# A change to a kernel

A Trainium2 kernel in raw Bass. Each change is traced through the code before it is run; then its result is given, and at the end why.

## The inputs

From the reference program:

~~~python
kernel_name = 'mk_seq_preln_d1_jaxref_r4_5c19c4'
~~~

The reference program's inputs, by name, type and shape:

~~~text
L0_attn_x: float32 [16, 512, 512]
L0_attn_Wq: float32 [256, 512]
L0_attn_Wk: float32 [256, 512]
L0_attn_Wv: float32 [512, 512]
L0_attn_Wog: float32 [512, 512]
L0_attn_Wig: float32 [8, 512]
L0_attn_big: float32 [8]
L0_attn_Wfg: float32 [8, 512]
L0_attn_bfg: float32 [8]
L0_attn_gamma: float32 [8, 64]
L0_attn_Wout: float32 [512, 512]
L0_ffn_w1: float32 [2048, 512]
L0_ffn_b1: float32 [2048]
L0_ffn_w2: float32 [512, 2048]
L0_ffn_b2: float32 [512]
~~~

## The kernel

This version passes the check below. Parts that the changes do not touch are left out, as marked.

~~~python
from contextlib import ExitStack
import concourse.bass as bass
from concourse import mybir
F32 = mybir.dt.float32
F16 = mybir.dt.float16
I32 = mybir.dt.int32
ALU = mybir.AluOpType
ACT = mybir.ActivationFunctionType
AX = mybir.AxisListType
RMAX = bass.bass_isa.ReduceOp.max
RADD = bass.bass_isa.ReduceOp.add
P = 128
# ... lines 13 to 16 left out
X_SCALE = 2.0 ** 11
# ... lines 18 to 20 left out
HI, LO = 0, 1
def at(b, per, k):
    return b * per + k
class Chain:
    def __init__(self, b, per):
        self.b, self.per, self.n = b, per, 0
    def next(self):
        self.n += 1
        assert self.n <= self.per, self.n
        return at(self.b, self.per, self.n)
DVE_L, DVE_A = 3, 6 + 4 + 4 * 5 + 4 + 2
POOL_A = 4
def block_program(nc, x, Wq, Wk, Wv, Wog, Wig, big, Wfg, bfg, gamma, Wout, w1, b1, w2, b2, out):
    B, S, D = x.shape
    QK, DV_ALL = Wq.shape[0], Wv.shape[0]
    NH, DHV = gamma.shape
    DQ = QK // NH
    FF = w1.shape[0]
    T = S // P
    KD = D // P
    NF = FF // P
# ... lines 42 to 44 left out
    GATE_F = 32
    GROWS = GATE_F + NH
    ROW_C, ROW_EM, ROW_G = range(3)
    STACK = 2 * 32 + NH
    UNITS = FF * D // (P * D)
    LATE = S - P
    G_V, G_QK, G_O, G_OUT = range(4)
    C_V, C_QK, C_O, C_OUT = (g * D for g in range(4))
    W_GATE, W_V, W_QK, W_O, W_OUT, W_GELU, GAMMA = range(7)
    EARLY, LATER = slice(W_GATE, W_QK), slice(W_QK, GAMMA)
    assert (T, KD, HG, QK, DV_ALL) == (4, 4, 2, 256, D)
# ... lines 56 to 62 stand in the diff
    U_T2 = -KD
    PF_USES = NF + T
    U_GT, U_U, U_H = 0, 1, T
# ... lines 66 to 68 left out
    with ExitStack() as ctx:
        def sb(name, shape, dt=F32):
            return ctx.enter_context(nc.sbuf_tensor(name, shape, dt))
        def pb(name):
            return ctx.enter_context(nc.psum_tensor(name, [P, 2, 512], F32))
        def sem(name):
            return ctx.enter_context(nc.semaphore(name))
        wT = sb("wT", [P, 2, KD, 4 * D], F16)
        wgT = sb("wgT", [P, KD, 2, P // 2], F16)
        w1T = sb("w1T", [P, KD, FF], F16)
        w2T = sb("w2T", [P, NF, D], F16)
        b1c = sb("b1c", [P, NF])
        b2r = sb("b2r", [P, D])
        gate_bias = sb("gate_bias", [GROWS, 1])
# ... lines 83 to 90 left out
        floor2 = sb("floor2", [P, 6])
        wscale = sb("wscale", [P, 6])
        winv = sb("winv", [P, 6])
# ... lines 94 to 101 stand in the diff
        xT = sb("xT", [P, 2, T, KD, P], F16)
        hoT = sb("hoT", [P, T, 2, KD, P], F16)
        x2T = sb("x2T", [P, 2, T, KD, P], F16)
# ... lines 105 to 109 left out
        sig = sb("sig", [P, T, D])
        dec = sb("dec", [P, NH, S])
# ... lines 112 to 114 left out
        gT = sb("gT", [P, 2, NF, S], F16)
        stack = sb("stack", [STACK, S])
        gtok = sb("gtok", [P, T, 3, NH])
# ... lines 118 to 123 stand in the diff
        cent = [kT[:, i, :] for i in range(2)]
        head_parts = [qT[:, i, :].bitcast(F16).rearrange("p (a d) -> p a d", a=2) for i in range(2)]
        square = ktok[:, 0:2, :]
# ... lines 127 to 129 left out
        def qst(b):
            return xres[:, :, :].bitcast(F16).rearrange("p t (a s) -> p (t a) s", s=S) if isinstance(b, int) and b == 0 \
                else gT[:, HI, NF - NH:NF, :]
        parts1, parts2 = (gT[:, LO, n * NF // 2:(n + 1) * NF // 2, :].rearrange("p (a t) d -> p a t d", a=2) for n in (1, 0))
        rows = gT[:, :, :, :].bitcast(F32).rearrange("p a n s -> p (a n s)").rearrange("p (n s) -> p n s", s=D)
        pa, pf, ps, ph = pb("pa"), pb("pf"), pb("ps"), pb("ph")
# ... lines 136 to 141 stand in the diff
        s_dchain = sem("s_dchain")
        s_sums = sem("s_sums")
        s_peak = sem("s_peak")
# ... lines 145 to 150 left out
        s_wfree = [sem(f"s_wfree{n}") for n in range(4)]
        s_abs = sem("s_abs")
        s_asum = sem("s_asum")
        s_allsum = sem("s_allsum")
        s_thr = sem("s_thr")
        s_low = [sem("s_low_pool"), sem("s_low_dve")]
        s_tern = sem("s_tern")
        s_ufill = sem("s_ufill")
        s_sign = sem("s_sign")
        s_low2, s_tern2 = sem("s_low2"), sem("s_tern2")
# ... lines 161 to 171 left out
        pf_free = [sem("pf_free0"), sem("pf_free1")]
# ... lines 173 to 216 left out
        PF_W1, PF_W2 = UNITS // 4, UNITS // 2
# ... lines 218 to 230 left out
        def by_tile(bank):
            return bank.rearrange("p (t c) -> p t c", c=P)
# ... lines 233 to 238 left out
        wbank = [ps[:, 0, :], ps[:, 1, :], pf[:, 0, :], pf[:, 1, :]]
        USES_V, USE_GATE, USES_QK, USES_O, USES_OUT = range(4), 4, range(5, 9), range(9, 13), range(13, 17)
        def group_rows(g):
# ... lines 242 to 249 stand in the diff
            return x2T[:, LO, u % 4, :, :].rearrange("p k c -> p (k c)")
        def pair_bank(q):
            return pf[:, q % 2, :].bitcast(F16).rearrange("p (u k c) -> p u k c", u=2, c=P)
        def load_w1(engine, n):
            engine.dma_start(rows[:, 4 * n:4 * n + 4, :],
                             w1.rearrange("(n p) d -> p n d", p=P)[:, 4 * n:4 * n + 4, :]).then_inc(s_w12[0][n], 16)
        block = ctx.enter_context(nc.Block())
        @block.sync
        def _(sp):
            sp.dma_start(xin[:, :, :], x[0].rearrange("(t p) d -> p t d", p=P)).then_inc(x_loaded, 16)
            for g, parts in enumerate(((Wv,), (Wq, Wk), (Wog,), (Wout,))):
                n = 0
                for w in parts:
                    k = w.shape[0] // P
                    sp.dma_start(group_rows(g)[:, n:n + k, :], w.rearrange("(n p) d -> p n d", p=P)).then_inc(s_wload[g], 16)
                    n += k
                if g == G_V:
                    sp.wait_ge(s_const, 1)
                    sp.dma_start(th[0:NH, :], Wig).then_inc(s_wload[4], 16)
                    sp.dma_start(th[GATE_F:GROWS, :], Wfg).then_inc(s_wload[4], 16)
                    sp.dma_start(gate_bias[0:NH, :], big.unsqueeze(1)).then_inc(s_bias, 16)
                    sp.dma_start(gate_bias[GATE_F:GROWS, :], bfg.unsqueeze(1)).then_inc(s_bias, 16)
            sp.dma_start(gcol[:, :], gamma.rearrange("h v -> (h v)").rearrange("(k p) -> p k", p=P),
                         allow_slow_non_contiguous=True).then_inc(s_small, 16)
            sp.dma_start(b1c[:, :], b1.rearrange("(n p) -> p n", p=P),
# ... lines 275 to 280 stand in the diff
                else:
                    sp.wait_ge(part2_ok, at(b - 1, 2, 2))
                sp.dma_start(xres[:, tiles, :], x[b].rearrange("(t p) d -> p t d", p=P)[:, tiles, :]
                             ).then_inc(res_last if tiles == RES_TILES[2] else res_loaded, 16)
            def gate_rows(b):
                sp.wait_ge(r_ok, at(b, 1, 1))
                sp.dma_start(gate_r[b], th[0:NH, :]).then_inc(r_stored, 16)
                sp.wait_ge(gate_act, at(b, 5, 4))
                sp.dma_start(gate_w[b], ge[:, 0:LATE]).then_inc(w_stored, 16)
                if not (isinstance(b, int) and b == 0):
                    sp.wait_ge(ph_fill, at(b, PH_USES, 0))
                sp.wait_ge(r_stored, at(b, 16, 16))
                for g in range(HG):
                    sp.dma_start(dec[:, g * H4:(g + 1) * H4, :],
                                 gate_r[b, g * H4:(g + 1) * H4, :].rearrange("h s -> (h s)").partition_broadcast(P)
                                 .rearrange("p (h s) -> p h s", s=S)).then_inc(r_loaded[g], 16)
                sp.wait_ge(w_stored, at(b, 16, 16))
# ... lines 298 to 301 left out
            def next_x(b):
                sp.dma_start(xin[:, :, :], x[b + 1].rearrange("(t p) d -> p t d", p=P)).then_inc(x_loaded, 16)
# ... lines 304 to 307 left out
            def transpose_x(b):
                sp.wait_ge(part1_ok, at(b, 1, -1))
                sp.wait_ge(pa_fill, pa_filled(b - 1, U_O + KD - 1))
# ... lines 311 to 313 left out
            def store(fb, t, wait=True):
                if wait:
                    result_ready(fb, t)
                sp.dma_start(out[fb, tok(t), :], x1b[:, t, :]).then_inc(out_stored[t], 16)
            def result_ready(fb, t):
                use = U_F2 + t
                sp.wait_ge(pf_free[use % 2], pf_done(fb, use))
            def heads_out(b, fb):
                for j in range(T):
                    if fb is not None and j < T - 1:
                        result_ready(fb, j)
                    sp.wait_ge(ho_lo[j], at(b, 1, 1))
# ... lines 326 to 334 left out
            sp.wait_ge(pa_fill, x_index(0, KD - 1) + 1)
            next_x(0)
            gate_rows(0)
            for n in range(4):
                sp.wait_ge(s_tern, 4 * (n + 1))
                sp.dma_start(rows[:, 4 * n:4 * n + 4, :],
                             w2.rearrange("(n p) (c d) -> p n c d", p=P, d=D)[:, n, :, :]).then_inc(s_w12[1][n], 16)
# ... lines 342 to 344 left out
            sp.wait_ge(pa_fill, x_index(1, KD - 1) + 1)
# ... lines 346 to 357 left out
            for t in range(T):
                sp.wait_ge(out_stored[t], 16 * B)
        @block.gpsimd
        def _(pool):
# ... lines 362 to 364 left out
            nc.gpsimd.memset(wgT[:, :, :, :], 0.0)
# ... lines 366 to 375 left out
            nc.gpsimd.affine_select(out=causal[:, :], in_=causal[:, :], compare_op=ALU.is_ge, fill=MASKED,
                                    base=0, pattern=[[1, P]], channel_multiplier=-1)
            nc.gpsimd.affine_select(out=own_head[:, :], in_=own_head[:, :], compare_op=ALU.is_ge, fill=0.0,
                                    base=0, pattern=[[-DQ, H4]], channel_multiplier=1).then_inc(s_pchain, 1)
            pool.wait_ge(s_pchain, 2)
# ... lines 381 to 389 stand in the diff
            def ternary_low():
                for u in range(0, UNITS, 2):
                    if u == 0:
# ... lines 393 to 399 stand in the diff
                        pool.wait_ge(r_loaded[n // 2], at(b, 16, 16))
                    rows_of = dec[:, 2 * n:2 * n + 2, :].rearrange("p h (t s) -> p (h t) s", s=P)
                    nc.gpsimd.tensor_tensor(rows_of, rows_of,
                                            causal[:, :].unsqueeze(1).to_broadcast([P, 2 * T, P]),
                                            ALU.add).then_inc(masked, 1)
# ... lines 405 to 415 left out
            def gated_lo(b, j):
                pool.wait_ge(ho_hi, at(b, T, j + 1))
                nc.gpsimd.tensor_tensor(head_parts[j % 2][:, LO, :], cent[j % 2], head_parts[j % 2][:, HI, :],
                                        ALU.subtract).then_inc(ho_lo[j], 1)
            def residual_bias(b, t):
# ... lines 421 to 424 left out
                nc.gpsimd.tensor_tensor(x1b[:, t, :], xres[:, t, :], b2r[:, :], ALU.add).then_inc(x1b_ok, 1)
# ... lines 426 to 429 left out
            def bounds(cols, sums, peaks, step):
# ... lines 431 to 435 left out
                nc.gpsimd.partition_all_reduce(bound[:, cols.start:last], peak[:, cols.start:last], P,
# ... lines 437 to 441 left out
            def sequence(b, ahead):
                if ahead:
                    layer_norm(b + 1)
# ... lines 445 to 456 stand in the diff
                gated_lo(b, T - 1)
                for t in range(T):
                    residual_bias(b, t)
# ... lines 460 to 465 left out
        def _(act):
            def sum_squares(g):
# ... lines 468 to 473 left out
                if g is None:
                    act.wait_ge(s_wload[4], 32)
                    nc.scalar.activation(sig[0:GROWS, 0, :], th, ACT.Square,
                                         accum_out=peak[0:GROWS, W_GATE:W_GATE + 1]).then_inc(s_sums, 1)
                else:
                    act.wait_ge(s_wload[g], 32 if g == G_QK else 16)
                    nc.scalar.activation(sig[:, :, :], group_rows(g), ACT.Square,
                                         accum_out=peak[:, W_V + g:W_V + g + 1]).then_inc(s_sums, 1)
            def weights_hi(*uses):
                for n in uses:
                    g, k = weight_use(n)
                    act.wait_ge(s_wfill, n + 1)
# ... lines 486 to 513 stand in the diff
                    nc.scalar.activation(w1T[:, :, 2 * q * P:(2 * q + 2) * P].rearrange("p k (u c) -> p u k c", c=P),
# ... lines 515 to 528 stand in the diff
                    for u in (2 * q, 2 * q + 1):
                        nc.scalar.activation(w2T[:, 4 * (u % 4):4 * (u % 4) + 4, tok(u // 4)],
                                             pf[:, u % 2, :].rearrange("p (k c) -> p k c", c=P),
                                             ACT.Sign).then_inc(pf_free[u % 2], 1)
            def split_hi(b, ks):
                for k in ks:
                    n = x_index(b, k)
                    act.wait_ge(pa_fill, n + 1)
                    nc.scalar.activation(xT[:, HI, :, k, :], by_tile(pa[:, n % 2, :]), ACT.Copy, scale=X_SCALE).then_inc(x_hi, 1)
            def tokens_hi(b):
                act.wait_ge(xn_ok, at(b, T, T))
                nc.scalar.activation(parts1[:, HI, :, :], xin[:, :, :], ACT.Copy, scale=X_SCALE).then_inc(part1_hi, 1)
            def tokens2_hi(fb, half):
                act.wait_ge(xn2_ok, at(fb, T, half.stop))
                nc.scalar.activation(parts2[:, HI, half, :], xres[:, half, :], ACT.Copy, scale=X_SCALE).then_inc(part2_hi, 1)
            def gates(b, fb):
                def between(*uses):
                    if isinstance(b, int) and b == 0:
                        weights_hi(*uses)
                act.wait_ge(pa_fill, pa_filled(b, U_GATE))
                nc.scalar.activation(th, pa[P // 2:P // 2 + GROWS, U_GATE % 2, :], ACT.Copy).then_inc(gate_lo, 1)
                act.wait_ge(pa_free[U_GATE % 2], pa_done(b, U_GATE))
                nc.scalar.activation(th, th, ACT.Tanh, bias=gate_bias[:, 0:1],
                                     scale=evac[0:GROWS, W_GATE:W_GATE + 1]).then_inc(tanh_ok, 1)
# ... lines 553 to 562 left out
                nc.scalar.activation(stack[32:32 + NH, :], gu, ACT.Exp, scale=-1.0).then_inc(gate_act, 1)
# ... lines 564 to 577 left out
            def output_gate(b, *ns):
                for n in ns:
                    use = U_O + n
                    act.wait_ge(pa_fill, pa_filled(b, use))
                    nc.scalar.activation(sig[:, n, :], pa[:, use % 2, :], ACT.Copy,
                                         scale=evac[:, W_O:W_O + 1]).then_inc(pa_free[use % 2], 1)
            def sigmoids(b):
                for n in (U_O + 2, U_O + 3):
                    act.wait_ge(pa_free[n % 2], pa_done(b, n))
                nc.scalar.activation(sig[:, :, :], sig[:, :, :], ACT.Sigmoid).then_inc(sig_ok, 1)
# ... lines 588 to 591 left out
            def keys(b, *ns):
                act.wait_ge(gate_act, at(b, 5, 5))
                for n in ns:
                    use = U_K + n
                    act.wait_ge(pa_fill, pa_filled(b, use))
                    nc.scalar.activation(kT[:, n, :], pa[:, use % 2, :], ACT.Copy,
                                         scale=evac[:, W_QK:W_QK + 1]).then_inc(pa_free[use % 2], 1)
            def queries(b, *ns):
# ... lines 600 to 602 left out
                for n in ns:
                    use = U_Q + n
                    act.wait_ge(pa_fill, pa_filled(b, use))
                    nc.scalar.activation(qT[:, n, :], pa[:, use % 2, :], ACT.Copy,
                                         scale=evac[:, W_GELU:W_GELU + 1]).then_inc(pa_free[use % 2], 1)
            def decay(b, first):
                act.wait_ge(masked, at(b, NH // 2, first // 2 + 1))
                if first == 0:
                    act.wait_ge(ph_free, at(b, PH_USES, U_GT + 1))
                for h in (first, first + 1):
                    for j in range(T):
                        last = nc.scalar.activation(dec[:, h, tok(j)], dec[:, h, tok(j)], ACT.Exp,
                                                    bias=gtok[:, j, ROW_C, h:h + 1])
                    last.then_inc(d_ok, 1)
            def split2_hi(fb, ks):
                for k in ks:
                    act.wait_ge(pf_fill, pf_filled(fb, U_T2 + k))
                    nc.scalar.activation(x2T[:, HI, :, k, :], by_tile(pf[:, (U_T2 + k) % 2, :]), ACT.Copy,
                                         scale=X_SCALE).then_inc(x2t_hi, 1)
            def gelu(fb, f):
# ... lines 623 to 628 left out
                nc.scalar.activation(g32[:, f % 2, :], pf[:, use % 2, :], ACT.Gelu, bias=b1c[:, f:f + 1],
                                     scale=1.0 / X_SCALE).then_inc(pf_free[use % 2], 1)
                act.wait_ge(pf_free[use % 2], pf_done(fb, use))
                nc.scalar.activation(gT[:, HI, f, :], g32[:, f % 2, :], ACT.Copy,
                                     scale=wscale[:, W_GELU:W_GELU + 1]).then_inc(g_hi, 1)
# ... lines 634 to 636 left out
            def gated_hi(b, j):
# ... lines 638 to 640 left out
                nc.scalar.activation(head_parts[j % 2][:, HI, :], cent[j % 2], ACT.Copy).then_inc(ho_hi, 1)
            def sequence(b, fb, ahead):
                gates(b, fb)
                run_f = fb is not None
                if run_f:
# ... lines 646 to 648 left out
                    if ahead:
                        tokens_hi(b + 1)
# ... lines 651 to 668 stand in the diff
                output_gate(b, 1)
                decay(b, 4)
                output_gate(b, 2)
                decay(b, 6)
                output_gate(b, 3)
                if run_f:
# ... lines 675 to 714 stand in the diff
            split_hi(0, range(KD))
# ... lines 716 to 721 stand in the diff
            sequence(B - 1, B - 2, False)
            split2_hi(B - 1, range(KD))
# ... lines 724 to 727 left out
        def _(dve):
            ch_setup = Chain(0, 99)
            def setup_step(ins):
                ins.then_inc(s_dchain, 1)
                dve.wait_ge(s_dchain, ch_setup.next())
            def largest():
                dve.wait_ge(s_ident, 1)
                for g in (G_O, G_OUT):
                    dve.wait_ge(s_wload[g], 16)
                    nc.vector.tensor_reduce(peak[:, W_V + g:W_V + g + 1], group_rows(g), AX.XY, ALU.max,
# ... lines 738 to 773 left out
            def weights_lo(*uses):
                for n in uses:
                    g, k = weight_use(n)
# ... lines 777 to 816 stand in the diff
                nc.vector.tensor_tensor(dif[:, :], stats[:, :, 1], stats[:, :, 4], ALU.subtract)
                nc.vector.tensor_tensor(dev[:, :], stats[:, :, 2], stats[:, :, 5], ALU.add).then_inc(order, 1)
                dve.wait_ge(order, ch.next())
                nc.vector.tensor_scalar(mean[:, :], mean[:, :], 0.5, None, ALU.mult)
                nc.vector.scalar_tensor_tensor(dif[:, :], dif[:, :], 0.25, dif[:, :], ALU.mult, ALU.mult)
                nc.vector.tensor_scalar(dev[:, :], dev[:, :], 1.0 / D, LN_EPS, ALU.mult, ALU.add).then_inc(order, 1)
                dve.wait_ge(order, ch.next())
            def norm_stats(b):
# ... lines 825 to 829 left out
                dve.wait_ge(dve_l, ch.next())
                mean_var(dve_l, ch)
                nc.vector.tensor_tensor(ve[:, :], dif[:, :], dev[:, :], ALU.add).then_inc(var1, 1)
            def norm_apply(b):
                dve.wait_ge(rstd1_ok, at(b, 1, 1))
                for t in range(T):
                    nc.vector.tensor_scalar(xin[:, t, :], xin[:, t, :], mean[:, t:t + 1], rstd[:, t:t + 1],
                                            ALU.subtract, ALU.mult).then_inc(xn_ok, 1)
            def split_lo(b, ks):
                for k in ks:
                    n = x_index(b, k)
                    dve.wait_ge(x_hi, b * KD + k + 1)
                    nc.vector.scalar_tensor_tensor(xT[:, LO, :, k, :], by_tile(pa[:, n % 2, :]), X_SCALE, xT[:, HI, :, k, :],
                                                   ALU.mult, ALU.subtract).then_inc(pa_free[n % 2], 1)
            def tokens_lo(b):
                dve.wait_ge(part1_hi, at(b, 1, -1))
                nc.vector.scalar_tensor_tensor(parts1[:, LO, :, :], xin[:, :, :], X_SCALE, parts1[:, HI, :, :],
                                               ALU.mult, ALU.subtract).then_inc(part1_ok, 1)
            def tokens2_lo(fb, half, n):
                dve.wait_ge(part2_hi, at(fb, 2, n + 1))
                nc.vector.scalar_tensor_tensor(parts2[:, LO, half, :], xres[:, half, :], X_SCALE, parts2[:, HI, half, :],
                                               ALU.mult, ALU.subtract).then_inc(part2_ok, 1)
            def gate_decay(b, ch, between):
                dve.wait_ge(gate_lo, at(b, 1, 1))
                nc.vector.tensor_tensor(th, pa[0:GROWS, U_GATE % 2, :], th, ALU.add).then_inc(pa_free[U_GATE % 2], 1)
                dve.wait_ge(tanh_ok, at(b, 1, 1))
                nc.vector.tensor_scalar(ge, th[GATE_F:GROWS, :], CAP, None, ALU.mult).then_inc(dve_a, 1)
                dve.wait_ge(dve_a, ch.next())
# ... lines 858 to 979 left out
            def residual(b, t, ch):
# ... lines 981 to 991 left out
                if t == T - 1:
                    mean_var(dve_a, ch)
                    nc.vector.tensor_tensor(ve[:, :], dif[:, :], dev[:, :], ALU.add).then_inc(var2, 1)
            def norm2_apply(fb, tiles):
                dve.wait_ge(rstd2_ok, at(fb, 1, 1))
                for t in tiles:
                    dve.wait_ge(x1b_ok, at(fb, T, t + 1))
                    nc.vector.tensor_scalar(xres[:, t, :], xres[:, t, :], mean[:, t:t + 1], rstd[:, t:t + 1],
                                            ALU.subtract, ALU.mult).then_inc(xn2_ok, 1)
            def split2_lo(fb, ks):
                for k in ks:
                    use = U_T2 + k
                    dve.wait_ge(x2t_hi, k + 1)
                    nc.vector.scalar_tensor_tensor(x2T[:, LO, :, k, :], by_tile(pf[:, use % 2, :]), X_SCALE, x2T[:, HI, :, k, :],
                                                   ALU.mult, ALU.subtract).then_inc(pf_free[use % 2], 1)
            def gelu_lo(fb, f, after_parts=None):
# ... lines 1008 to 1010 left out
                nc.vector.scalar_tensor_tensor(gT[:, LO, f, :], g32[:, f % 2, :], wscale[:, W_GELU:W_GELU + 1],
                                               gT[:, HI, f, :], ALU.mult, ALU.subtract).then_inc(gs_ok, 1)
            def result(fb, t):
# ... lines 1014 to 1016 left out
                nc.vector.scalar_tensor_tensor(x1b[:, t, :], pf[:, use % 2, :], winv[:, W_GELU:W_GELU + 1], x1b[:, t, :],
                                               ALU.mult, ALU.add).then_inc(pf_free[use % 2], 1)
            def sequence(b, fb, ahead):
                ca = Chain(b, DVE_A)
                run_f = fb is not None
# ... lines 1022 to 1025 left out
                if run_f:
                    for n, half in enumerate(HALVES):
                        tokens2_lo(fb, half, n)
                else:
                    weights_lo(*USES_O[0:2])
                if ahead:
                    norm_apply(b + 1)
                if not run_f:
                    weights_lo(*USES_O[2:4])
                split_parts(b, ca, U_K, kT[:, :, :])
                for h in range(H4):
                    stack_heads(kst, (HI, HI, LO, LO), h, k_ok)
                    if h == 1:
                        keys_first(b)
# ... lines 1040 to 1046 stand in the diff
                dve.wait_ge(kq_ok, at(b, H4, H4))
                if run_f and ahead:
                    tokens_lo(b + 1)
                def hidden(*fs):
                    if run_f:
# ... lines 1052 to 1054 left out
                for n in range(NH):
                    if not run_f:
                        ternary(2 * n, 2 * n + 1)
                    weigh(b, n)
                    hidden(2 + n)
# ... lines 1060 to 1100 stand in the diff
                assert ca.n == DVE_A, ca.n
            norm_stats(0)
            norm_apply(0)
            bounds(EARLY, 1)
            split_lo(0, (0, 1))
            scales(EARLY, 1)
            split_lo(0, (2, 3))
            weights_lo(*USES_V)
            weights_lo(USE_GATE)
# ... lines 1110 to 1117 left out
            split2_lo(B - 1, range(KD))
# ... lines 1119 to 1122 left out
        @block.tensor
        def _(pe):
            PARTS = ((HI, HI), (HI, LO), (LO, HI))
# ... lines 1126 to 1132 stand in the diff
                        pe.wait_ge(s_wload[4], 32)
# ... lines 1134 to 1140 stand in the diff
                        else:
                            last = nc.tensor.transpose(bank[:, i * GROWS:(i + 1) * GROWS], th[:, tok(i)],
                                                       ident[0:GROWS, 0:GROWS])
# ... lines 1144 to 1150 stand in the diff
                    pe.wait_ge(pf_free[q % 2], q // 2)
                for i in range(2):
                    for k in range(KD):
                        last = nc.tensor.transpose(pair_bank(q)[:, i, k, :], tern(2 * q + i)[:, tok(k)], ident16[:, :])
                last.then_inc(s_ufill, 1)
            def ternary2_transpose(q):
                pe.wait_ge(s_sign, q + 1)
                pe.wait_ge(s_tern2, q + 1)
                for n in range(2):
                    pe.wait_ge(pf_free[n], PF_W1 + q)
                for k in range(KD):
                    nc.tensor.matmul(pf[:, 0, tok(k)], tern(2 * q)[:, tok(k)], ident16[:, :], start=True, stop=False)
                    nc.tensor.matmul(pf[:, 0, tok(k)], low(2 * q)[:, tok(k)], ident16[:, :], start=False, stop=True)
                    last = nc.tensor.matmul(pf[:, 1, tok(k)], tern(2 * q + 1)[:, tok(k)], ident16[:, :], start=True, stop=True)
                last.then_inc(s_ufill2, 1)
# ... lines 1166 to 1170 left out
            def take_pf(fb, use):
                pe.wait_ge(pf_free[use % 2], pf_taken(fb, use))
# ... lines 1173 to 1176 left out
            def transposes(b, ks):
                for k in ks:
                    n = x_index(b, k)
                    bank = pa[:, n % 2, :]
                    if n >= 2:
                        pe.wait_ge(pa_free[n % 2], n // 2)
                    for t in range(T):
                        if k == 0:
                            pe.wait_ge(xn_ok, at(b, T, t + 1))
                        last = nc.tensor.transpose(bank[:, tok(t)], xin[:, t, tok(k)], ident[:, :])
                    last.then_inc(pa_fill, 1)
# ... lines 1188 to 1193 left out
            def gates(b):
                bank = take_pa(b, U_GATE)
# ... lines 1196 to 1201 left out
            def features(b, use, col):
                bank = take_pa(b, use)
# ... lines 1204 to 1208 left out
            def tokens(b, use, src, col):
                bank = take_pa(b, use)
# ... lines 1211 to 1275 left out
            def project(b, t):
                pe.wait_ge(hoT_loaded[t], at(b, 16, 16))
                tokens(b, U_Y + t, hoT[:, t, :, :, :], C_OUT)
            def transposes2(fb, ks):
                for k in ks:
                    bank = take_pf(fb, U_T2 + k)
# ... lines 1282 to 1286 left out
            def up(fb, f):
                bank = take_pf(fb, U_F1 + f)
# ... lines 1289 to 1297 left out
            def down(fb, t, fs):
                bank = take_pf(fb, U_F2 + t) if fs[0] == 0 else pf[:, (U_F2 + t) % 2, :]
# ... lines 1300 to 1307 left out
            FIRST, SECOND, ALL = range(NF // 2), range(NF // 2, NF), range(NF)
            QUARTER = [range(NF // 4 * i, NF // 4 * (i + 1)) for i in range(4)]
            def sequence(b, fb, ahead):
# ... lines 1311 to 1314 left out
                def model(t, fs):
                    if fb is not None:
                        down(fb, t, fs)
                first = fb is None
                def prepare(*uses):
                    if first:
                        weights(*uses)
# ... lines 1322 to 1339 left out
                if first:
                    weights_ready(*USES_O)
# ... lines 1342 to 1348 left out
                for n in range(NH):
                    if n != 1:
                        scores(b, max(n, 1))
# ... lines 1352 to 1400 stand in the diff
                if ahead:
                    x_ready(b + 1)
            weights(*USES_V)
            transposes(0, range(KD))
            weights(USE_GATE)
# ... lines 1406 to 1410 left out
            transposes2(B - 1, range(KD))
# ... lines 1412 to 1431 left out
~~~

## The check

Each version is built for the chip and then run in the instruction-level simulator with its race detector on. The run must end, and the outputs must be finite and agree with the reference within bounds. A version can fail by a data race, a semaphore race, a deadlock, NaN or inf, wrong values, a read of memory that it has not written, or a refusal by the build. The simulator fills memory that was never written with NaN and refuses most reads of bytes that still belong to an earlier tile.

## Change 1, to the kernel above

~~~diff
--- before.py
+++ after.py
@@ -56,7 +56,7 @@
     HEADS = [g * H4 + h for h in range(H4) for g in range(HG)]
     U_GATE, U_V, U_K, U_Q, U_O, U_KLAST = 0, 1, 5, 7, 9, 13
     U_Y = 14
-    X_PAIRS = (U_Y + 1, U_Y + 2)
+    X_PAIRS = (U_Y, U_Y + 1)
     PA_USES = U_Y + T
     PS_USES = (1 + NH // 2, NH // 2)
     U_F1, U_F2 = 0, NF
@@ -94,8 +94,8 @@
         gcol = sb("gcol", [P, KD])
         split_scale = sb("split_scale", [P, 2])
         evac = sb("evac", [P, 6])
-        asum = sb("asum", [P, UNITS // 2])
-        thr = sb("thr", [P, 4])
+        asum1, asum2 = sb("asum1", [P, UNITS // 2]), sb("asum2", [P, KD])
+        w12 = sb("w12", [P, 4, 2])
         xin = sb("xin", [P, T, D])
         xres = sb("xres", [P, T, D])
         x1b = sb("x1b", [P, T, D])
@@ -118,6 +118,7 @@
         stats = sb("stats", [P, T, 6])
         mean, dif, dev, ve, rstd = (sb(n, [P, T]) for n in ("mean", "dif", "dev", "ve", "rstd"))
         den, hsum, hvar, hinv = (sb(n, [P, NH]) for n in ("den", "hsum", "hvar", "hinv"))
+        asums, totals, thr, nthr = (w12[:, i, :] for i in range(4))
         gu, gl = g32[0:NH, 0, :], g32[0:NH, 1, :]
         gi, gf = kT[0:NH, 0, :], kT[0:NH, 1, :]
         th, ge = qT[0:GROWS, 0, :], qT[0:NH, 1, :]
@@ -136,6 +137,7 @@
         s_wload = [sem(f"s_wload{g}") for g in range(5)]
         s_bias, s_small = sem("s_bias"), sem("s_small")
         s_w12 = [[sem(f"s_w{w}load{n}") for n in range(4)] for w in (1, 2)]
+        s_w2early = [sem(f"s_w2early{n}") for n in range(4)]
         s_const = sem("s_const")
         s_ident = sem("s_ident")
         s_pchain = sem("s_pchain")
@@ -242,8 +244,13 @@
             return x1b[:, :, :] if g == G_OUT else rows[:, 4 * g:4 * g + 4, :]
         def weight_use(n):
             return (None, None) if n == USE_GATE else divmod(n - (n > USE_GATE), KD)
-        def w_read(n):
-            return n // 4 + 1
+        def w_bank(n):
+            return n % 2 if n in USES_OUT else n % 4
+        def w_taken(n):
+            return sum(w_bank(m) == w_bank(n) for m in range(n))
+        def early_w2(n):
+            return (dec[:, 0:T, :], dec[:, T:2 * T, :], xres[:, :, :],
+                    x2T[:, :, :, :, :].bitcast(F32).rearrange("p a t k c -> p (a t k c)").rearrange("p (t d) -> p t d", d=D))[n]
         def tern(u):
             return x2T[:, HI, u % 4, :, :].rearrange("p k c -> p (k c)")
         def low(u):
@@ -275,6 +282,8 @@
                          allow_slow_non_contiguous=True).then_inc(s_small, 16)
             sp.dma_start(b2r[:, :], b2.partition_broadcast(P)).then_inc(s_small, 16)
             load_w1(sp, G_OUT)
+            for n in range(4):
+                sp.dma_start(early_w2(n), w2.rearrange("(n p) (c d) -> p n c d", p=P, d=D)[:, n, :, :]).then_inc(s_w2early[n], 16)
             def residual(b, tiles):
                 if isinstance(b, int) and b == 0:
                     sp.wait_ge(ps_fill, sum(PS_USES))
@@ -381,9 +390,9 @@
             nc.gpsimd.affine_select(out=own_head[:, :], in_=own_head[:, :], compare_op=ALU.is_ge, fill=0.0,
                                     base=DQ - 1, pattern=[[DQ, H4]], channel_multiplier=-1)
             nc.gpsimd.tensor_copy(ident16[:, :], ident[:, :]).then_inc(s_ident, 1)
-            def w_sum(n):
-                pool.wait_ge(s_asum, n + 1)
-                nc.gpsimd.partition_all_reduce(thr[:, 1:2], thr[:, 0:1], P, RADD).then_inc(s_allsum, 1)
+            def w_sums():
+                pool.wait_ge(s_asum, 1)
+                nc.gpsimd.partition_all_reduce(totals, asums, P, RADD).then_inc(s_allsum, 1)
             def layer_norm(b):
                 pool.wait_ge(var1, at(b, 1, 1))
                 nc.gpsimd.tensor_tensor(rstd[:, :], ve[:, :], half[:, 0:T], ALU.pow).then_inc(rstd1_ok, 1)
@@ -393,7 +402,7 @@
                         pool.wait_ge(s_thr, 1)
                     if u >= 4:
                         pool.wait_ge(s_tern, u - 3)
-                    nc.gpsimd.tensor_scalar(low(u), rows[:, u, :], thr[:, 3:4], None, ALU.is_le).then_inc(s_low[0], 1)
+                    nc.gpsimd.tensor_scalar(low(u), rows[:, u, :], nthr[:, 0:1], None, ALU.is_le).then_inc(s_low[0], 1)
             def decay(b):
                 for n in range(NH // 2):
                     if n % 2 == 0:
@@ -445,12 +454,10 @@
                 first = isinstance(b, int) and b == 0
                 decay(b)
                 if first:
-                    w_sum(0)
+                    w_sums()
                     ternary_low()
                 weigh_queries(b)
                 head_norm(b, 0)
-                if first:
-                    w_sum(1)
                 for j in range(1, T):
                     gated_lo(b, j - 1)
                     head_norm(b, j)
@@ -486,28 +493,29 @@
                     if n in (USES_V[0], USES_QK[0]):
                         act.wait_ge(s_scales, 1 if n == USES_V[0] else 2)
                     if g is None:
-                        nc.scalar.activation(wgT[:, :, HI, 0:GROWS], wbank[n % 4][:, 0:KD * GROWS].rearrange("p (k r) -> p k r", r=GROWS),
+                        nc.scalar.activation(wgT[:, :, HI, 0:GROWS], wbank[w_bank(n)][:, 0:KD * GROWS].rearrange("p (k r) -> p k r", r=GROWS),
                                              ACT.Copy, scale=wscale[:, W_GATE:W_GATE + 1]).then_inc(s_whi, 1)
                     else:
                         scale = gcol[:, k:k + 1] if g == G_OUT else wscale[:, W_V + g:W_V + g + 1]
-                        nc.scalar.activation(wT[:, HI, k, g * D:(g + 1) * D], wbank[n % 4], ACT.Copy,
+                        nc.scalar.activation(wT[:, HI, k, g * D:(g + 1) * D], wbank[w_bank(n)], ACT.Copy,
                                              scale=scale).then_inc(s_whi, 1)
             def replace_rows(g):
                 act.wait_ge(s_wfill, (USES_V, USES_QK, USES_O)[g][-1] + 1)
                 if g == G_O:
                     act.wait_ge(s_peak, 1)
                 load_w1(act, g)
-            def absolute_sums(w, done, *ns):
+            def absolute_sums2():
+                for n in range(4):
+                    act.wait_ge(s_w2early[n], 16)
+                    nc.scalar.activation(early_w2(n), early_w2(n), ACT.Abs, accum_out=asum2[:, n:n + 1]).then_inc(s_abs, 1)
+            def absolute_sums1(done, *ns):
                 for i, n in enumerate(ns):
-                    act.wait_ge(s_w12[w][n // 2], 16)
-                    if done + i > 0:
-                        act.wait_ge(s_abs, done + i)
-                    else:
+                    act.wait_ge(s_w12[0][n // 2], 16)
+                    act.wait_ge(s_abs, 4 + done + i)
+                    if done + i == 0:
                         act.wait_ge(gate_act, 5)
-                    if w == 1 and n == 0:
-                        act.wait_ge(s_asum, 1)
                     nc.scalar.activation(g32[:, :, :], rows[:, 2 * n:2 * n + 2, :], ACT.Abs,
-                                         accum_out=asum[:, n:n + 1]).then_inc(s_abs, 1)
+                                         accum_out=asum1[:, n:n + 1]).then_inc(s_abs, 1)
             def ternary_out(*pairs):
                 for q in pairs:
                     act.wait_ge(s_ufill, q + 1)
@@ -515,14 +523,13 @@
                                          pair_bank(q), ACT.Copy).then_inc(pf_free[q % 2], 1)
             def signs(*pairs):
                 for q in pairs:
-                    if q == 0:
-                        act.wait_ge(s_thr, 2)
+                    act.wait_ge(s_w12[1][q // 2], 16)
                     if q < 2:
                         act.wait_ge(s_ufill, UNITS // 2)
                     else:
                         act.wait_ge(s_ufill2, q - 1)
-                    nc.scalar.activation(tern(2 * q), rows[:, 2 * q, :], ACT.Sign, bias=thr[:, 3:4])
-                    nc.scalar.activation(low(2 * q), rows[:, 2 * q, :], ACT.Sign, bias=thr[:, 2:3]).then_inc(s_sign, 1)
+                    nc.scalar.activation(tern(2 * q), rows[:, 2 * q, :], ACT.Sign, bias=nthr[:, 1:2])
+                    nc.scalar.activation(low(2 * q), rows[:, 2 * q, :], ACT.Sign, bias=thr[:, 1:2]).then_inc(s_sign, 1)
             def ternary2_out(*pairs):
                 for q in pairs:
                     act.wait_ge(s_ufill2, q + 1)
@@ -651,18 +658,18 @@
                     queries(b, 1)
                 else:
                     weights_hi(*USES_O[0:2])
-                    absolute_sums(0, 0, 6)
+                    absolute_sums1(0, 6)
                     keys(b, 0)
                     replace_rows(G_QK)
                     weights_hi(*USES_O[2:4])
                     keys(b, 1)
                     replace_rows(G_O)
                     gate_columns(b)
-                    absolute_sums(0, 1, 7, 0)
+                    absolute_sums1(1, 7, 0)
                     queries(b, 0)
-                    absolute_sums(0, 3, 1)
+                    absolute_sums1(3, 1)
                     queries(b, 1)
-                    absolute_sums(0, 4, 2, 3, 4, 5)
+                    absolute_sums1(4, 2, 3, 4, 5)
                 decay(b, 0)
                 output_gate(b, 0)
                 decay(b, 2)
@@ -675,40 +682,39 @@
                     for f in range(NF):
                         gelu(fb, f)
                 else:
-                    ternary_out(*range(0, 5))
-                    for n in range(3):
-                        absolute_sums(1, UNITS // 2 + n, n)
-                        ternary_out(5 + n)
-                    absolute_sums(1, UNITS // 2 + 3, 3, 4, 5)
-                    weights_hi(*USES_OUT)
-                    absolute_sums(1, UNITS // 2 + 6, 6, 7)
-                def between(make, use=()):
+                    ternary_out(0)
+                    sigmoids(b)
+                    ternary_out(*range(1, 8))
+                def between(make=(), use=(), out=()):
                     if not run_f:
+                        ternary2_out(*use)
                         signs(*make)
-                        ternary2_out(*use)
+                        weights_hi(*out)
+                between((0, 1))
+                between((2,), (0,))
+                between((), (1,))
                 squares(b, 0)
-                sigmoids(b)
+                if run_f:
+                    sigmoids(b)
+                between(out=USES_OUT[0:2])
+                between((3,), (2,))
                 squares(b, 1)
                 gated_hi(b, 0)
-                between((0,))
-                between((1,))
+                between(out=USES_OUT[2:4])
+                between((4,), (3,))
                 squares(b, 2)
-                between((), (0,))
-                between((2,))
                 gated_hi(b, 1)
-                between((), (1,))
+                between((5,), (4,))
                 squares(b, 3)
-                between((3,), (2,))
                 gated_hi(b, 2)
-                between((4,), (3,))
                 if not run_f:
                     split_hi(b + 1, (0, 1))
-                between((5,), (4,))
+                between((6,), (5,))
                 gated_hi(b, 3)
-                between((6,), (5,))
                 if not run_f:
                     split_hi(b + 1, (2, 3))
-                between((7,), (6, 7))
+                between((7,), (6,))
+                between((), (7,))
             sum_squares(G_V)
             sum_squares(None)
             sum_squares(G_QK)
@@ -716,6 +722,7 @@
             weights_hi(*USES_V)
             weights_hi(USE_GATE)
             replace_rows(G_V)
+            absolute_sums2()
             sequence(0, None, True)
             with act.Fori(1, B - 1) as b:
                 sequence(b, b - 1, True)
@@ -777,40 +784,43 @@
                     dve.wait_ge(s_whi, n + 1)
                     if g is None:
                         hi, lo = (wgT[:, :, part, 0:GROWS] for part in (HI, LO))
-                        src = wbank[n % 4][:, 0:KD * GROWS].rearrange("p (k r) -> p k r", r=GROWS)
+                        src = wbank[w_bank(n)][:, 0:KD * GROWS].rearrange("p (k r) -> p k r", r=GROWS)
                         scale = wscale[:, W_GATE:W_GATE + 1]
                     else:
                         hi, lo = (wT[:, part, k, g * D:(g + 1) * D] for part in (HI, LO))
-                        src = wbank[n % 4]
+                        src = wbank[w_bank(n)]
                         scale = gcol[:, k:k + 1] if g == G_OUT else wscale[:, W_V + g:W_V + g + 1]
-                    nc.vector.scalar_tensor_tensor(lo, src, scale, hi, ALU.mult, ALU.subtract).then_inc(s_wfree[n % 4], 1)
-            def threshold(w):
-                dve.wait_ge(s_abs, UNITS // 2 * (w + 1))
-                nc.vector.tensor_reduce(thr[:, 0:1], asum[:, :], AX.X, ALU.add).then_inc(s_asum, 1)
-                dve.wait_ge(s_allsum, w + 1)
-                nc.vector.tensor_scalar(thr[:, 2:3], thr[:, 1:2], 1.0 / (FF * D), 0.7, ALU.mult, ALU.mult).then_inc(s_dchain, 1)
-                dve.wait_ge(s_dchain, ch_setup.next())
-                nc.vector.tensor_scalar(thr[:, 3:4], thr[:, 2:3], -1.0, None, ALU.mult).then_inc(s_thr, 1)
-                dve.wait_ge(s_thr, w + 1)
+                    nc.vector.scalar_tensor_tensor(lo, src, scale, hi, ALU.mult, ALU.subtract).then_inc(s_wfree[w_bank(n)], 1)
+            def thresholds():
+                dve.wait_ge(s_abs, 4 + UNITS // 2)
+                nc.vector.tensor_reduce(asums[:, 0:1], asum1[:, :], AX.X, ALU.add)
+                nc.vector.tensor_reduce(asums[:, 1:2], asum2[:, :], AX.X, ALU.add).then_inc(s_asum, 1)
+                dve.wait_ge(s_allsum, 1)
+                setup_step(nc.vector.tensor_scalar(thr, totals, 1.0 / (FF * D), 0.7, ALU.mult, ALU.mult))
+                nc.vector.tensor_scalar(nthr, thr, -1.0, None, ALU.mult).then_inc(s_thr, 1)
+                dve.wait_ge(s_thr, 1)
             def ternary(*units):
                 for u in units:
                     by_pool = u % 2 == 0
                     if not by_pool:
                         if u >= 4:
                             dve.wait_ge(s_tern, u - 3)
-                        nc.vector.tensor_scalar(low(u), rows[:, u, :], thr[:, 3:4], None, ALU.is_le).then_inc(s_low[1], 1)
+                        nc.vector.tensor_scalar(low(u), rows[:, u, :], nthr[:, 0:1], None, ALU.is_le).then_inc(s_low[1], 1)
                     dve.wait_ge(s_low[u % 2], u // 2 + 1)
                     if u >= 4:
                         dve.wait_ge(s_ufill, u // 2 - 1)
-                    nc.vector.scalar_tensor_tensor(tern(u), rows[:, u, :], thr[:, 2:3], low(u), ALU.is_ge,
+                    nc.vector.scalar_tensor_tensor(tern(u), rows[:, u, :], thr[:, 0:1], low(u), ALU.is_ge,
                                                    ALU.subtract).then_inc(s_tern, 1)
             def ternary2(q):
                 u = 2 * q + 1
+                dve.wait_ge(s_w12[1][q // 2], 16)
                 if q >= 2:
                     dve.wait_ge(s_ufill2, q - 1)
-                nc.vector.tensor_scalar(low(u), rows[:, u, :], thr[:, 3:4], None, ALU.is_le).then_inc(s_low2, 1)
+                else:
+                    dve.wait_ge(s_ufill, UNITS // 2)
+                nc.vector.tensor_scalar(low(u), rows[:, u, :], nthr[:, 1:2], None, ALU.is_le).then_inc(s_low2, 1)
                 dve.wait_ge(s_low2, q + 1)
-                nc.vector.scalar_tensor_tensor(tern(u), rows[:, u, :], thr[:, 2:3], low(u), ALU.is_ge,
+                nc.vector.scalar_tensor_tensor(tern(u), rows[:, u, :], thr[:, 1:2], low(u), ALU.is_ge,
                                                ALU.subtract).then_inc(s_tern2, 1)
             def mean_var(order, ch):
                 nc.vector.tensor_tensor(mean[:, :], stats[:, :, 1], stats[:, :, 4], ALU.add)
@@ -1040,7 +1050,7 @@
                         chunk_decay(b)
                 dve.wait_ge(k_ok, at(b, H4, H4))
                 if not run_f:
-                    threshold(0)
+                    thresholds()
                 split_parts(b, ca, U_Q, qT[:, :, :])
                 for h in range(H4):
                     stack_heads(qst(b), (HI, LO, HI, LO), h, kq_ok)
@@ -1060,41 +1070,39 @@
                     if n == 3:
                         keys_last(b)
                         state(b, 0)
+                def between(q, *uses):
+                    if not run_f:
+                        ternary2(q)
+                        weights_lo(*uses)
+                between(0)
                 state(b, 1)
                 hidden(10, 11, 12)
+                between(1)
                 state(b, 2)
                 hidden(13, 14, 15)
                 def done(t):
                     if run_f:
                         result(fb, t)
-                def between(q):
-                    if not run_f:
-                        ternary2(q)
                 done(0)
                 head_stats(b, 0, ca)
-                if not run_f:
-                    weights_lo(*USES_OUT)
-                    threshold(1)
+                between(2, *USES_OUT[0:2])
                 head_stats(b, 1, ca)
-                between(0)
-                between(1)
                 done(1)
+                between(3, *USES_OUT[2:4])
                 head_stats(b, 2, ca)
-                between(2)
-                between(3)
+                between(4)
                 head_stats(b, 3, ca)
                 done(2)
-                between(4)
+                between(5)
+                if not run_f:
+                    split_lo(b + 1, (0, 1))
                 gated(b, 3)
-                between(5)
+                between(6)
                 residual(b, 0, ca)
                 if not run_f:
-                    split_lo(b + 1, (0, 1))
-                between(6)
+                    split_lo(b + 1, (2, 3))
                 between(7)
                 residual(b, 1, ca)
-                if not run_f:
-                    split_lo(b + 1, (2, 3))
                 residual(b, 2, ca)
                 done(3)
                 residual(b, 3, ca)
@@ -1126,7 +1134,7 @@
             def weights(*uses):
                 for n in uses:
                     g, k = weight_use(n)
-                    bank = wbank[n % 4]
+                    bank = wbank[w_bank(n)]
                     if n == 0:
                         pe.wait_ge(s_ident, 1)
                     if g is None:
@@ -1134,7 +1142,7 @@
                     elif k == 0:
                         pe.wait_ge(s_wload[g], 32 if g == G_QK else 16)
                     if n >= 4:
-                        pe.wait_ge(s_wfree[n % 4], n // 4)
+                        pe.wait_ge(s_wfree[w_bank(n)], w_taken(n))
                     for i in range(4):
                         if g is not None:
                             last = nc.tensor.transpose(bank[:, tok(i)], group_rows(g)[:, i, tok(k)], ident[:, :])
@@ -1144,7 +1152,7 @@
                     last.then_inc(s_wfill, 1)
             def weights_ready(*uses):
                 for n in uses:
-                    pe.wait_ge(s_wfree[n % 4], w_read(n))
+                    pe.wait_ge(s_wfree[w_bank(n)], w_taken(n) + 1)
             def ternary_transpose(q):
                 pe.wait_ge(s_tern, 2 * q + 2)
                 if q >= 2:
@@ -1352,49 +1360,40 @@
                     if first:
                         ternary_transpose(n)
                     hidden(2 + n)
+                def between(q, *uses):
+                    if first:
+                        ternary2_transpose(q)
+                        weights(*uses)
                 outer(b, 1)
                 hidden(10, 11, 12)
+                between(0)
                 outer(b, 2)
                 hidden(13, 14, 15)
-                def between(q):
-                    if first:
-                        ternary2_transpose(q)
+                between(1)
                 model(0, ALL)
                 chunk(b, 0)
-                if first:
-                    for n in range(2):
-                        pe.wait_ge(pf_free[n], PF_W1)
-                    weights(*USES_OUT)
+                prepare(*USES_OUT[0:2])
                 model(1, FIRST)
                 chunk(b, 1)
                 model(1, SECOND)
-                if first:
-                    weights_ready(*USES_OUT)
+                between(2, *USES_OUT[2:4])
                 chunk(b, 2)
-                between(0)
                 model(2, FIRST)
-                between(1)
+                between(3)
                 chunk(b, 3)
-                between(2)
                 model(2, SECOND)
-                between(3)
-                project(b, 0)
                 between(4)
                 if first:
-                    transposes(b + 1, (0,))
-                model(3, QUARTER[0])
+                    transposes(b + 1, (0, 1))
+                    weights_ready(*USES_OUT)
+                project(b, 0)
+                model(3, FIRST)
+                between(5)
                 if first:
-                    transposes(b + 1, (1,))
-                model(3, QUARTER[1])
-                between(5)
+                    transposes(b + 1, (2, 3))
                 project(b, 1)
-                if first:
-                    transposes(b + 1, (2,))
+                model(3, SECOND)
                 between(6)
-                model(3, QUARTER[2])
-                if first:
-                    transposes(b + 1, (3,))
-                model(3, QUARTER[3])
                 project(b, 2)
                 between(7)
                 project(b, 3)
~~~

### Trace

1. Hunks in order.
   - `X_PAIRS` moves to `(U_Y, U_Y + 1)`.
   - `asum`/`thr` become `asum1` [P,8], `asum2` [P,4] and `w12` [P,4,2], with views `asums, totals, thr, nthr`.
   - `s_w2early` adds four semaphores. `w_bank`, `w_taken` and `early_w2` are new.
   - SP loads w2 early into `dec`, `xres` and `x2T`.
   - Pool: one `w_sums`. ACT: `absolute_sums2`, `absolute_sums1`, new waits in `signs`, a new tail order.
   - DVE: `thresholds`, waits in `ternary2`, a new tail order. PE: `w_bank` waits and a new tail order.

2. Shapes of the early load. `w2...[:, n, :, :]` is [128,4,512]. `dec[:, 0:T, :]` and `dec[:, T:2 * T, :]` are [128,4,512], and so is `xres`. `x2T` holds 2*4*4*128 = 4096 fp16, which is 2048 fp32, or 4x512. All four agree. SBUF grows by 32 bytes per partition. The total cannot be formed from the printed lines.

3. Can the early bytes be overwritten before ACT has summed them?
   - `dec`: the r_loaded DMAs follow `sp.wait_ge(gate_act, at(b, 5, 4))`. gate_act is raised in `gates(0)`, and `absolute_sums2()` stands before `sequence(0, None, True)` on ACT's FIFO queue.
   - `xres`: DVE writes `qst(0)` after `thresholds()`, which begins `dve.wait_ge(s_abs, 4 + UNITS // 2)`, that is 12. SP's residual load waits for all nine ps fills, later still.
   - `x2T`: Pool waits `s_thr` at u=0, and DVE's `ternary` comes after `thresholds`.
   Each reuse is behind the sums. Scratch uses in left-out lines cannot be judged.

4. Counts of `s_abs`. `absolute_sums2` gives 1 to 4. `absolute_sums1` receives done 0 (unit pair 6), 1 (7, 0), 3 (1) and 4 (2, 3, 4, 5). Its waits are 4+0 through 4+7, so the total is 12. The g32 overwrite is ordered by that wait, and the first use keeps `act.wait_ge(gate_act, 5)`. All eight columns of asum1 and all four of asum2 are written.

5. Threshold chain. Two reduces write asums columns 0 and 1. Only the second raises s_asum. VectorE's queue is FIFO, and the pair writes disjoint words with neither reading the other. Pool sums both columns into `totals`. DVE waits `s_allsum` 1, and `setup_step` orders thr before nthr. w1 uses column 0 and w2 column 1 everywhere: `nthr[:, 1:2]` and `thr[:, 1:2]` in signs and ternary2.

6. `signs` loses `act.wait_ge(s_thr, 2)`. Does ACT read thr unordered? It now waits `s_w12[1][q // 2]`. That DMA is issued after SP's `s_tern` wait of 4*(n+1), and DVE raises s_tern only after its own `dve.wait_ge(s_thr, 1)`. The threshold therefore precedes it. Rows 4n to 4n+3 belong to pairs 2n and 2n+1, which matches q // 2.

7. Slots for w2. ACT writes slots 0, 2, 0, ... and DVE 1, 3, 1, .... For q=0,1 both wait s_ufill 8, so every w1 transpose has finished. For q=2 both wait s_ufill2 1, the reader of q=0; for q=7 they wait 6, the reader of q=5. These are the right releases.

8. Weight banks. USES_OUT 13, 14, 15, 16 take banks 1, 0, 1, 0. `w_taken`: 13 gives 3 (1, 5, 9), 14 gives 4 (0, 4, 8, 12), 15 gives 4, 16 gives 5. Final `weights_ready` waits are 4, 5, 5, 6, which are the true totals. For n up to 12 the count is n // 4, as before. wbank 0 and 1 are the ps banks. The first fills still come after `chunk(b, 0)`. The removed version filled uses 13 and 16 there, in ps1 and ps0, and left them occupied across chunk 1, so nothing new overlaps scores at that point. Chunks 2 and 3 now also run around them; the body of chunk is left out, but chunk 1 stood in that position before.

9. pf banks. OUT no longer uses pf, so the removed `PF_W1` wait belongs to it. `ternary2_transpose(0)` itself waits `PF_W1 + 0` = 4, the four ternary_out releases per bank. For q=7 it waits 11, after T2out(6).

10. Deadlock in the tails, where T2 is the ternary2 step. PE: outer1, T2(0), outer2, T2(1), chunk0, W13-14, chunk1, T2(2), W15-16, chunk2, T2(3), chunk3, T2(4).
   - In ACT's `between` the use comes before the make: signs 0,1; out0; signs2; out1; squares0; hi13-14; out2; signs3; squares1; gated_hi0; hi15-16; out3; signs4.
   - DVE T2(0) and T2(1) need only s_ufill 8 and the load, so neither blocks state1 or state2.
   - Use 15 needs lo13, which needs hi13, after squares0, after chunk0. No loop.
   - hi15 stands after gated_hi0, and DVE's lo15 before head_stats2. Should gated(0) lie in head_stats2, this would be a cycle. The body is left out. Only `gated(b, 3)` is called after head_stats3, and Pool runs `gated_lo(b, j - 1)` before `head_norm(b, j)`, so gated(0) belongs with head_stats1. The printed structure gives no cycle.

11. The rest of the tail. PE: transposes 0,1; project0; T2(5); transposes 2,3; project1; T2(6); project2; T2(7). This is pair, U_Y, pair, U_Y+1, which matches the new X_PAIRS. pa alternates: transpose 3 reuses project0's bank and needs residual0. DVE runs split_lo 0,1; gated3; T2(6); residual0; split_lo 2,3. T2(6) needs s_ufill2 5, from PE's T2(4). Project1 needs transpose 2's bank, freed by split_lo(2), which follows split_hi after gated_hi3, and gated3 is already issued on DVE. ACT's out5 needs T2(5) after project0, whose hoT[0] depends on gated 0 only. signs7 needs s_ufill2 6, from T2(5). DVE's T2(7) needs the same 6. All advance. SP's x_index(1, 3) wait is met earlier than before.

12. Moved `sigmoids`: it still follows output_gate 3 on ACT and waits pa_free for U_O+2 and U_O+3, so sig is complete.

13. Later aliases of rows. Batch 1's qst covers rows 4 to 7, finished by pairs 2 and 3. parts1 covers rows 12 to 15, and tokens_hi(2) follows signs(7) on ACT and waits for xn_ok from DVE after ternary2(7). These are ordered.

14. Weighing: no fault follows from the printed lines. The riskiest new access is `early_w2` borrowing dec, xres and x2T; `dve.wait_ge(s_abs, 4 + UNITS // 2)` and the gate_act wait close it. The remaining doubt is an ACT/DVE cycle or a scratch alias in left-out lines. The forecast is a pass.

Verdict before the run: it passes the check (chance of passing: 82 in 100).

### Result

The version passed the check.

## Why change 1 passed

A near version deadlocked:

~~~text
DeadlockException: Deadlock detected!
simulate(): machine quiescent with 9 timeline(s) still parked — deadlock:
  Core 0: PE waits for ACT, ACT waits for PE.
  The program has branches, so an instruction said to be still to come may never run.
  Core 0: PE is stuck at I-3519 (EventSemaphore, just before kernel.py:1169): s_sign (Sem143) is 7 and must be >= 8. ACT I-821 (Activation, kernel.py:532) would add 1, but comes 4 instructions after I-816, where ACT is stuck.
  Core 0: ACT is stuck at I-816 (Activation, kernel.py:537): s_ufill2 (Sem146) is 7 and must be >= 8. PE I-3532 (Matmult, kernel.py:1171) would add 1, but comes 13 instructions after I-3519, where PE is stuck.
[cut]
~~~

From that version to this one:

~~~diff
--- before.py
+++ after.py
@@ -714,5 +714,6 @@
                 if not run_f:
                     split_hi(b + 1, (2, 3))
-                between((7,), (6, 7))
+                between((7,), (6,))
+                between((), (7,))
             sum_squares(G_V)
             sum_squares(None)
~~~

The easiest place to break is ACT's tail for the second weight. The change makes `between` run `ternary2_out(*use)` before `signs(*make)`, the reverse of the old body. A use must therefore never name a pair whose sign is made in the same call or later.

`ternary2_out(q)` waits `s_ufill2` at q + 1, raised by PE's `ternary2_transpose(q)`. That in turn waits `s_sign` at q + 1, raised by ACT's `signs(q)`.

The near version ended with `between((7,), (6, 7))`, so ACT reached the wait of `ternary2_out(7)` before `signs(7)`. The message shows that: ACT stuck at I-816 with `s_ufill2` 7 and needing 8, PE stuck at I-3519 with `s_sign` 7 and needing 8, the sign I-821 four instructions behind I-816. Under the old body the same arguments gave signs 7, then outs 6 and 7.

This version has `between((7,), (6,))` and `between((), (7,))`. `ternary2_out(6)` needs 7, from a transpose whose sign `between((6,), (5,))` has already made. `signs(7)` needs 6. PE then makes transpose 7, and the last call takes it out. The rule comes from the code: an in-order queue must not wait for work that needs its own later instruction.

The trace in hindsight. The forecast was right. Steps 10 and 11 decided it: step 10 saw that the use now precedes the make, and step 11 checked `signs(7)` against `s_ufill2` 6. 

Step 11's "All advance" left out the deciding pair: `ternary2_out(6)` at 7 before `signs(7)`, and `ternary2_out(7)` at 8 after it.

Placing `gated(0)` in step 10 was a guess over a left-out body, and step 3 left scratch aliases open. The run ended cleanly, so it shows no cycle there and no race that the detector saw; a simulator pass does not settle the chip.

To carry over. When a helper's consume and produce halves are swapped, recheck every call's arguments, the last call above all. With the consume half first, a call that consumes the very item it produces deadlocks if the consumer waits through another engine for that product.
